# Decoder layer with folded linear self-attention, masked cross-attention and gated feed-forward

A Trainium2 kernel in raw Bass, and a series of changes to it. Each change is traced through the code, then its result is given.

`context_and_gram` streams the rows of `x` through a four-deep ring, splits each tile into high and low parts, and accumulates one Gram matrix per batch in PSUM with three matmuls per product; it also projects the context into `kt` and `vn`. `fold` copies those by DMA into head-wise blocks of `k_both` and `v_both`, and turns the softmax-free self-attention into one matrix per batch, `m_hi` and `m_lo`, with a row `c_row`. `attend` runs 16 groups of 256 tokens, eight units each, and overlaps the scores, softmax, transposes and value products of one group with the self-attention and queries of the next. `feed` applies the output projection and the gated feed-forward part from scratch tensors in DRAM. Inside each of these parts the order between engines comes from hand-written semaphores: `Count` for running totals and `Signal` for per-group counts that start one group ahead.

## The inputs

The reference program's inputs, by name, type and shape:

~~~text
x: float32 [2, 2048, 512]
ctx_1024: float32 [2, 154, 512]
mask_Bx1xSxS2_ik1: int32 [2, 1, 2048, 154]
L0_attn_w_qkv: float32 [1536, 512]
L0_attn_b_qkv: float32 [1536]
L0_attn_w_o: float32 [512, 512]
L0_attn_b_o: float32 [512]
L0_xattn_W_q: float32 [512, 512]
L0_xattn_b_q: float32 [512]
L0_xattn_W_k: float32 [512, 512]
L0_xattn_b_k: float32 [512]
L0_xattn_W_v: float32 [512, 512]
L0_xattn_b_v: float32 [512]
L0_xattn_W_o: float32 [512, 512]
L0_xattn_b_o: float32 [512]
L0_ffn_W_r: float32 [512, 512]
L0_ffn_W_k: float32 [512, 512]
L0_ffn_W_v: float32 [512, 512]
L0_ffn_mu_r: float32 [512]
L0_ffn_mu_k: float32 [512]
~~~

## The kernel

This version passes the check below. Parts that the changes do not touch are left out, as marked.

~~~python
import numpy as np
import concourse.bass as bass
from concourse import mybir
from concourse.alu_op_type import AluOpType as ALU
F32 = mybir.dt.float32
F32R = mybir.dt.float32r
I32 = mybir.dt.int32
ACT = mybir.ActivationFunctionType
P = 128
B, S, D = 2, 2048, 512
KT = D // P
CTX = 154
HEADS, DK = 16, D // 16
HPG = P // DK
HG = HEADS // HPG
GK = HPG * CTX
HALF = GK // 2
CH = -(-GK // P)
SELF_DH = 64
GT = 256
TPG = GT // P
NG = B * S // GT
UNITS = HG * TPG
EPS = 1e-5
SCALE = float(DK) ** -0.5
NEG = -float(2.0 ** 100)
HUGE = 3.0e38
COLS = ("self_bq", "self_bv", "cross_bq", "cross_bk", "mu_r", "mu_k")
FEED_WEIGHTS = ("cross_wo", "ffn_wk", "ffn_wr", "ffn_wv")
ROWS = ("self_bk", "self_bv_row", "self_bo", "cross_bv", "cross_bo")
class Signal:
    def __init__(self, nc, ctx, name, per, producer, step=1, done=0):
        self.sem = ctx.enter_context(nc.semaphore(name))
        self.per, self.step = per, step
        producer.sem_inc(self.sem, (1 + done) * per * step)
    def by(self, instruction):
        instruction.then_inc(self.sem, self.step)
    def wait(self, engine, n, k):
        engine.wait_ge(self.sem, (n * self.per + (self.per + k)) * self.step)
class Count:
    def __init__(self, nc, ctx, name, step=1):
        self.sem, self.n, self.step = ctx.enter_context(nc.semaphore(name)), 0, step
    def did(self, instruction):
        instruction.then_inc(self.sem, self.step)
        self.n += self.step
        return self.n
    def wait(self, engine, value=None):
        engine.wait_ge(self.sem, self.n if value is None else value)
class Map:
    def __init__(self, nc):
        self.nc, self.at, self.end = nc, -(-nc.sbuf_base // 32) * 32, nc.sbuf_usable_end
    def place(self, name, shape, dtype=F32):
        size = 4 * int(np.prod(shape[1:]))
        t = self.nc.alloc_sbuf_tensor_at(name, list(shape), dtype, offset=self.at)
        self.at += -(-size // 32) * 32
        assert self.at <= self.end, (name, self.at, self.end)
        return t
    def pair(self, name, shape):
        return self.place(name + "_hi", shape, F32R), self.place(name + "_lo", shape, F32R)
    def joined_pair(self, name, shape, axis):
        both = self.place(name, shape[:axis] + [2] + shape[axis:], F32R)
        half = lambda i: both[(slice(None),) * axis + (i,)]
        return both, half(0), half(1)
def f32(ap):
    return ap.bitcast(F32)
def three_pass(pe, out, sta, mov, first=True, last=True):
    pe.matmul(out, sta[0], mov[0], start=first, stop=False, skip_group_check=True)
    pe.matmul(out, sta[0], mov[1], start=False, stop=False, skip_group_check=True)
    return pe.matmul(out, sta[1], mov[0], start=False, stop=last, skip_group_check=True)
def context_and_gram(nc, io, mem, kv, col_sb, gram, fold_w, m_base):
    from contextlib import ExitStack
    x_sum, k_both, v_both = kv[4:]
    sp, act, pe, dve, pool = nc.sync, nc.scalar, nc.tensor, nc.vector, nc.gpsimd
    rows_of = [(r, min(P, B * CTX - r)) for r in range(0, B * CTX, P)]
    RING = 4
    with ExitStack() as ctx:
        ctx_t = mem.place("ctx_t", [P, KT, B * CTX])
        w_k = mem.place("w_k_raw", [P, KT, D])
        w_v = mem.place("w_v_raw", [P, KT, D])
        bv_row = mem.place("cross_bv_row", [P, D])
        v_raw = mem.place("v_raw", [P, len(rows_of), D])
        x_in = [mem.place(f"x_in{i}", [P, D]) for i in range(RING)]
        x_hi = [mem.place(f"x_hi{i}", [P, D], F32R) for i in range(RING)]
        x_lo = [mem.place(f"x_lo{i}", [P, D], F32R) for i in range(RING)]
        assert mem.at <= m_base
        mem.at = m_base
        kt, kt_hi, kt_lo = mem.joined_pair("kt", [P, KT, B * CTX], 1)
        vn, vn_hi, vn_lo = mem.joined_pair("vn", [P, len(rows_of), D], 2)
        block = ctx.enter_context(nc.Block())
        loads = [Count(nc, ctx, f"ctx_load{i}", 16) for i in range(5)]
        weights_in = Count(nc, ctx, "fold_weights_in", 16)
        mm = Count(nc, ctx, "ctx_mm")
        on_dve = Count(nc, ctx, "ctx_dve")
        on_act = Count(nc, ctx, "ctx_act")
        zeroed = Count(nc, ctx, "kv_zeroed")
        alone = ctx.enter_context(nc.semaphore("alone_gram"))
        def stands_alone(engine):
            engine.sem_inc(alone, 1)
        sum_zero = zeroed.did(pool.memset(x_sum[:], 0.0))
        for t in (v_both, k_both):
            zeroed.did(pool.memset(f32(t[:]), 0.0))
        PASSES = S // P // RING
        x_here = [Signal(nc, ctx, f"x_here{i}", 1, sp, 16) for i in range(RING)]
        split_hi = Signal(nc, ctx, "gram_hi", RING, act)
        split_lo = Signal(nc, ctx, "gram_lo", RING, dve)
        summed = Signal(nc, ctx, "gram_sum", RING, pool)
        used = Signal(nc, ctx, "gram_mm", RING, pe)
        def gram_load(n):
            for t in range(RING):
                split_lo.wait(sp, n - 1, t + 1)
                summed.wait(sp, n - 1, t + 1)
                stands_alone(sp)
                x_here[t].by(sp.dma_start(x_in[t][:], io["x_rows"][bass.ds((n * RING + t) * P, P), :]))
        def gram_pass(b, n, first, last):
            for t in range(RING):
                x_here[t].wait(act, n, 1)
                used.wait(act, n - 1, t + 1)
                split_hi.by(act.activation(x_hi[t][:], x_in[t][:], ACT.Copy))
                split_hi.wait(dve, n, t + 1)
                used.wait(dve, n - 1, t + 1)
                split_lo.by(dve.tensor_tensor(x_lo[t][:], x_in[t][:], f32(x_hi[t][:]), ALU.subtract))
                x_here[t].wait(pool, n, 1)
                summed.wait(pool, n, t)
                summed.by(pool.tensor_tensor(x_sum[:, b, :], x_sum[:, b, :], x_in[t][:], ALU.add))
                split_lo.wait(pe, n, t + 1)
                for i in range(KT):
                    c0 = min(i * P, D - 2 * P)
                    cols = slice(i * P, (i + 1) * P)
                    m = three_pass(pe, gram[b][i][:, c0:D], (x_hi[t][:, cols], x_lo[t][:, cols]),
                                   (x_hi[t][:, c0:D], x_lo[t][:, c0:D]),
                                   first=first and t == 0, last=last and t == RING - 1)
                used.by(m)
        gram_load(0)
        x_here[0].wait(act, 0, 1)
        loads[0].did(act.dma_start(ctx_t[:], io["ctx_cols"].rearrange("(k p) n -> p k n", p=P)))
        loads[1].did(act.dma_start(w_v[:], io["cross_wv"].rearrange("(k p) n -> p k n", p=P)))
        loads[2].did(act.dma_start(w_k[:], io["cross_wk"].rearrange("(k p) n -> p k n", p=P)))
        loads[3].did(act.dma_start(bv_row[:], io["rows"][3:4, :].broadcast_to([P, D])))
        loads[4].did(act.dma_start(col_sb[:], io["cols"]))
        zeroed.wait(pool, sum_zero)
        gram_pass(0, 0, True, False)
        loads[0].wait(pe)
        loads[1].wait(pe)
# ... lines 144 to 162 left out
        loads[4].wait(dve)
        bk = col_sb[:, 3 * KT:4 * KT]
        for m4 in range(KT):
            bank = gram[1][(m4 - 1) % KT]
            if m4:
                on_dve.wait(pe, v_read[m4 - 1])
            for k in range(KT):
                m = pe.matmul(bank[:, 0:B * CTX], w_k[:, k, m4 * P:(m4 + 1) * P], ctx_t[:, k, :],
                              start=(k == 0), stop=(k == KT - 1))
            done = mm.did(m)
            mm.wait(act, done)
            hi = on_act.did(act.activation(kt_hi[:, m4, :], bank[:, 0:B * CTX], ACT.Identity,
                                           bias=bk[:, m4:m4 + 1]))
            on_act.wait(dve, hi)
            k_done = on_dve.did(dve.scalar_tensor_tensor(kt_lo[:, m4, :], bank[:, 0:B * CTX],
                                                         bk[:, m4:m4 + 1], f32(kt_hi[:, m4, :]),
                                                         ALU.add, ALU.subtract))
        with nc.Fori(1, PASSES - 1) as n:
            gram_load(n)
            gram_pass(0, n, False, False)
        gram_load(PASSES - 1)
        gram_pass(0, PASSES - 1, False, True)
        gram_load(PASSES)
        on_dve.wait(pe, k_done)
        gram_pass(1, PASSES, True, False)
        weights_in.did(act.dma_start(fold_w["self_wv"][:], io["self_wv"].rearrange("(k p) n -> p k n", p=P)))
        with nc.Fori(PASSES + 1, 2 * PASSES - 1) as n:
            gram_load(n)
            gram_pass(1, n, False, False)
        gram_load(2 * PASSES - 1)
        gram_pass(1, 2 * PASSES - 1, False, True)
        weights_in.wait(sp)
    placements = []
    for j in range(HPG):
        for b in range(B):
            key = 0
            while key < CTX:
                row, flat = b * CTX + key, j * CTX + key
                n = min(CTX - key, P - row % P, P - flat % P)
                placements.append((
                    v_both[flat % P:flat % P + n, b, flat // P]
                    .rearrange("p x g f -> p (x g) f")[:, :, j * DK:(j + 1) * DK],
                    vn[row % P:row % P + n, row // P]
                    .rearrange("p x (g f) -> p (x g) f", g=HG)[:, :, j * DK:(j + 1) * DK]))
                key += n
# ... lines 208 to 212 left out
def fold(nc, io, mem, kv, col_sb, gram, psum8, fold_w, m_out, c_row, w_q_raw, placements, early):
    from contextlib import ExitStack
    x_sum = kv[4]
    m_hi, m_lo = m_out
    wq_hi, wq_lo, x_in, xt_hi, xt_lo = early
    ident, ones = io["ident"], io["ones"]
    sp, act, pe, dve, pool = nc.sync, nc.scalar, nc.tensor, nc.vector, nc.gpsimd
    with ExitStack() as ctx:
# ... lines 221 to 226 left out
        bq_wide = mem.place("bq_wide", [P, KT, P])
        ctx.enter_context(nc.Block())
        rows_in = Count(nc, ctx, "self_rows_in", 16)
        wq_in = Count(nc, ctx, "cross_wq_in", 16)
        x_here = Count(nc, ctx, "first_x_in", 16)
        placed = Count(nc, ctx, "kv_placed", 16)
        weights_in = {name: Count(nc, ctx, name + "_in", 16) for name in ("self_wk", "self_wo", "self_wq")}
        mm = Count(nc, ctx, "fold_mm")
        dv = Count(nc, ctx, "fold_dve")
        ac = Count(nc, ctx, "fold_act")
        pz = Count(nc, ctx, "fold_pool")
        for name, c in weights_in.items():
            c.did(sp.dma_start(fold_w[name][:], io[name].rearrange("(k p) n -> p k n", p=P)))
        for r in range(3):
            rows_in.did(sp.dma_start(rows[:, r, :], io["rows"][r:r + 1, :].broadcast_to([P, D])))
        wq_in.did(sp.dma_start(w_q_raw[:], io["cross_wq"].rearrange("(k p) n -> p k n", p=P)))
        for dst, src in placements:
            placed.did(sp.dma_start(f32(dst), f32(src)))
        pz.did(pool.memset(kv_t[:], 0.0))
        g_done = []
        for b in range(B):
            for i in range(KT):
                c0 = min(i * P, D - 2 * P)
                if i % 2:
                    g_done.append((ac, ac.did(act.activation(g[:, b, i, c0:D], gram[b][i][:, c0:D], ACT.Copy))))
                else:
                    g_done.append((dv, dv.did(dve.tensor_copy(g[:, b, i, c0:D], gram[b][i][:, c0:D]))))
        for k in range(KT):
            bq = dv.did(dve.tensor_scalar(bq_wide[:, k, :], ones[:], col_sb[:, k:k + 1], None, ALU.mult))
        lower = [(i, j) for i in range(KT) for j in range(i) if j * P < min(i * P, D - 2 * P)]
        for c, v in g_done:
            c.wait(pe, v)
# ... lines 259 to 265 left out
        for b in range(B):
            for n, (i, j) in enumerate(lower):
                bank = psum8[2 * b + 1] if n < KT else psum8[4 + b]
                m = pe.transpose(bank[:, (n % KT) * P:(n % KT + 1) * P], g[:, b, j, i * P:(i + 1) * P], ident[:])
            mirrored[b] = mm.did(m)
        g_whole, s_done = {}, {}
# ... lines 272 to 285 left out
        def next_bank():
            n = order[turn[0] % 8]
            turn[0] += 1
            if n in last_read:
                c, v = last_read[n]
                c.wait(pe, v)
            return n, psum8[n]
# ... lines 293 to 367 left out
        for b in range(B):
            ac.wait(pe, u_done[b])
            dv.wait(pe, bq)
            n, bank = next_bank()
            for q in range(KT):
                m = pe.matmul(bank[:], bq_wide[:, q, :], g[:, b, q, :], start=(q == 0), stop=(q == KT - 1))
            v = mm.did(m)
            mm.wait(dve, v)
            last_read[n] = (dv, dv.did(dve.tensor_tensor(c_row[:, b, :], bank[:], rows[:, 2, :], ALU.add)))
        placed.wait(act)
        placed.wait(dve)
        weights_in["self_wq"].wait(pe)
        for b in range(B):
            for i in range(KT):
                n, bank = next_bank()
                for q in range(KT):
                    m = pe.matmul(bank[:], w_q[:, q, i * P:(i + 1) * P], g[:, b, q, :],
                                  start=(q == 0), stop=(q == KT - 1))
                v = mm.did(m)
                mm.wait(act, v)
                copied = ac.did(act.activation(t[:, b, i, :], bank[:], ACT.Copy))
                last_read[n] = (ac, copied)
                ac.wait(dve, copied)
                eye = dv.did(dve.tensor_tensor(t[:, b, i, i * P:(i + 1) * P], t[:, b, i, i * P:(i + 1) * P],
                                               ident[:], ALU.add))
                dv.wait(act, eye)
                hi = ac.did(act.activation(m_hi[:, b, i, :], t[:, b, i, :], ACT.Copy))
                ac.wait(dve, hi)
                dv.did(dve.tensor_tensor(m_lo[:, b, i, :], t[:, b, i, :], f32(m_hi[:, b, i, :]), ALU.subtract))
def attend(nc, io, mem, kv, col_sb, psum, m_in, c_row, early, scratch, feed_raw, feed_raw_in):
    from contextlib import ExitStack
    k_hi, k_lo, v_hi, v_lo = kv[:4]
    m_hi, m_lo = m_in
    ident = io["ident"]
    x1_dram, o_dram = scratch
    sp, act, pe, dve, pool = nc.sync, nc.scalar, nc.tensor, nc.vector, nc.gpsimd
    BUFS = 4
    LEAD = 3
    with ExitStack() as ctx:
        wq_hi, wq_lo, x_in, xt_hi, xt_lo = early
        x1 = mem.place("x1", [P, TPG, D])
        x1t_hi, x1t_lo = mem.pair("x1t", [P, KT, GT])
        q = mem.place("q", [P, HG, 2, GT], F32R)
        prob = [mem.place(f"prob{i}", [P, CH * P]) for i in range(BUFS)]
        out_t = mem.place("out_t", [P, HG, GT])
        mask_in = mem.place("mask_in", [P, TPG, CTX], I32)
        mask_add = [mem.place(f"mask_add{i}", [P, TPG, CTX]) for i in range(B)]
        stats = mem.place("stats", [P, TPG, 6])
        moments = mem.place("moments", [P, TPG, 2])
        var_eps = mem.place("var_eps", [P, TPG])
        rstd = mem.place("rstd", [P, TPG])
        neg_half = mem.place("neg_half", [P, TPG])
        row_min = mem.place("row_min", [P, BUFS, HPG])
        row_sum = mem.place("row_sum", [P, BUFS, HPG])
        row_inv = mem.place("row_inv", [P, BUFS, HPG])
        pt = [mem.pair(f"prob_t{i}", [P, CH, GT]) for i in range(2)]
        ctx.enter_context(nc.Block())
        setup = Count(nc, ctx, "attend_constants")
        alone = ctx.enter_context(nc.semaphore("alone_attend"))
        sig = lambda name, per, eng, step=1, done=0: Signal(nc, ctx, name, per, eng, step, done)
        x_here = sig("x_here", 1, sp, 16, 1)
        x_hi_ok, x_lo_ok = sig("x_hi_ok", 1, act, 1, 1), sig("x_lo_ok", 1, pool, 1, 1)
# ... lines 430 to 441 left out
        def stands_alone(engine):
            engine.sem_inc(alone, 1)
        def token0(b, j):
            return j * GT + b * S
# ... lines 446 to 450 left out
        def load_x(n, b, j):
            x_hi_ok.wait(sp, n - 1, 1)
            x_lo_ok.wait(sp, n - 1, 1)
            stands_alone(sp)
            x_here.by(sp.dma_start(x_in[:], io["x_cols"].rearrange("(k p) n -> p k n", p=P)
                                   [:, :, bass.ds(token0(b, j), GT)]))
        def load_mask(n, b, j):
            mask_ok.wait(sp, n - 1, 1)
            stands_alone(sp)
            mask_here.by(sp.dma_start(mask_in[:], io["mask"][bass.ds(token0(b, j), GT), :]
                                      .rearrange("(t p) c -> p t c", p=P)))
        def split_x(n):
            x_here.wait(act, n, 1)
            y_mm.wait(act, n - 1, TPG)
            x_hi_ok.by(act.activation(xt_hi[:], x_in[:], ACT.Copy))
            x_hi_ok.wait(pool, n, 1)
            y_mm.wait(pool, n - 1, TPG)
            x_lo_ok.by(pool.tensor_tensor(xt_lo[:], x_in[:], f32(xt_hi[:]), ALU.subtract))
        def make_mask(n, b):
            mask_here.wait(dve, n, 1)
            if not (isinstance(n, int) and n == 0):
                s_min.wait(dve, n - B, UNITS)
            mask_ok.by(dve.tensor_scalar(mask_add[b][:], mask_in[:], 0.0, NEG, ALU.is_equal, ALU.mult))
        def y_product(n, b, t):
            if t == 0:
                q_lo_ok.wait(pe, n - 1, 2)
                x_hi_ok.wait(pe, n, 1)
                x_lo_ok.wait(pe, n, 1)
            else:
                y_read.wait(pe, n, t)
            for k in range(KT):
                cols = slice(t * P, (t + 1) * P)
                m = three_pass(pe, psum["next"][:], (xt_hi[:, k, cols], xt_lo[:, k, cols]),
                               (m_hi[:, b, k, :], m_lo[:, b, k, :]), first=(k == 0), last=(k == KT - 1))
            y_mm.by(m)
        def y_finish(n, b, t):
            y_mm.wait(dve, n, t + 1)
            if t == 0:
                tr_mm.wait(dve, n - 1, TPG)
                x1_kept.wait(dve, n - 1, 1)
            y_read.by(dve.tensor_tensor(x1[:, t, :], psum["next"][:], c_row[:, b, :], ALU.add))
            y_read.wait(dve, n, t + 1)
            y_stat.by(dve.bn_stats(stats[:, t, :], x1[:, t, :]))
            y_stat.wait(dve, n, t + 1)
            stands_alone(dve)
            y_mom.by(dve.bn_aggr(moments[:, t, :], stats[:, t, :]))
            if t == TPG - 1:
                y_mom.wait(dve, n, TPG)
                y_rstd.wait(dve, n - 1, 1)
                y_var.by(dve.tensor_scalar(var_eps[:], moments[:, :, 1], EPS, None, ALU.add))
                y_var.wait(pool, n, 1)
                x1_ok.wait(pool, n - 1, TPG)
                y_rstd.by(pool.tensor_tensor(rstd[:], var_eps[:], neg_half[:], ALU.pow))
        def x1_finish(n, b, j):
            y_rstd.wait(dve, n, 1)
            for t in range(TPG):
                x1_ok.by(dve.tensor_scalar(x1[:, t, :], x1[:, t, :], moments[:, t, 0:1], rstd[:, t:t + 1],
                                           ALU.subtract, ALU.mult))
            x1_ok.wait(sp, n, TPG)
            stands_alone(sp)
            x1_kept.by(sp.dma_start(x1_dram[bass.ds(token0(b, j), GT), :].rearrange("(t p) d -> p t d", p=P), x1[:]))
        def x1_transpose(n, t):
            bank = psum["next"] if t == 0 else psum["value"]
            x1_ok.wait(pe, n, t + 1)
            if t == 0:
                y_read.wait(pe, n, TPG)
            else:
                o_read.wait(pe, n - 1, 1)
            for k in range(KT):
                m = pe.transpose(bank[:, k * P:(k + 1) * P], x1[:, t, k * P:(k + 1) * P], ident[:])
            tr_mm.by(m)
        def x1t_split(n, t):
            bank = (psum["next"] if t == 0 else psum["value"])[:].rearrange("p (k n) -> p k n", k=KT)
            cols = slice(t * P, (t + 1) * P)
            tr_mm.wait(act, n, t + 1)
            q_mm.wait(act, n - 1, 2)
            x1t_hi_ok.by(act.activation(x1t_hi[:, :, cols], bank, ACT.Copy))
            x1t_hi_ok.wait(dve, n, t + 1)
            x1t_lo_ok.by(dve.tensor_tensor(x1t_lo[:, :, cols], bank, f32(x1t_hi[:, :, cols]), ALU.subtract))
        def q_product(n, h):
            if h == 0:
                x1t_lo_ok.wait(pe, n, TPG)
            else:
                q_lo_ok.wait(pe, n, h)
            for i in range(2):
                cols = slice((2 * h + i) * P, (2 * h + i + 1) * P)
                for k in range(KT):
                    m = three_pass(pe, psum["next"][:, i * GT:(i + 1) * GT], (wq_hi[:, k, cols], wq_lo[:, k, cols]),
                                   (x1t_hi[:, k, :], x1t_lo[:, k, :]), first=(k == 0), last=(k == KT - 1))
            q_mm.by(m)
        def q_split(n, h):
            q_mm.wait(act, n, h + 1)
            s_mm.wait(act, n - 1, UNITS * (h + 1) // 2)
            bq = col_sb[:, 2 * KT:3 * KT]
            piece = [(2 * h + i, pair, slice(pair * P // 2, (pair + 1) * P // 2),
                      slice(i * GT, (i + 1) * GT)) for i in range(2) for pair in range(2)]
            for g, pair, rows, cols in piece:
                m = act.activation(q[rows, g, pair, :], psum["next"][rows, cols], ACT.Identity, bias=bq[rows, g:g + 1])
            q_hi_ok.by(m)
            q_hi_ok.wait(dve, n, h + 1)
            for g, pair, rows, cols in piece:
                other = slice((1 - pair) * P // 2, (2 - pair) * P // 2)
                m = dve.scalar_tensor_tensor(q[other, g, pair, :], psum["next"][rows, cols], bq[rows, g:g + 1],
                                             f32(q[rows, g, pair, :]), ALU.add, ALU.subtract)
            q_lo_ok.by(m)
        def scores(n, b, u):
            g, t = divmod(u, TPG)
            bank = psum["scores"]
            if u % (UNITS // 2) == 0:
                q_lo_ok.wait(pe, n, 1 + u // (UNITS // 2))
            s_min.wait(pe, n, u)
            cols = slice(t * P, (t + 1) * P)
            for keys in (k_hi, k_lo):
                for h in range(2):
                    m = pe.matmul(bank[:, h, 0:HALF], q[:, g, h, cols], keys[:, b, g, h * HALF:(h + 1) * HALF],
                                  start=keys is k_hi, stop=keys is k_lo, skip_group_check=True)
            s_mm.by(m)
        def masked_min(n, b, u):
            t, buf = u % TPG, u % BUFS
            if u == 0:
                mask_ok.wait(dve, n, 1)
            s_mm.wait(dve, n, u + 1)
            t_mm.wait(dve, n, u + 1 - BUFS)
            stands_alone(dve)
            for h in range(HPG):
                m = dve.tensor_tensor_reduce(prob[buf][:, h * CTX:(h + 1) * CTX],
                                             psum["scores"][:, h // 2, (h % 2) * CTX:(h % 2 + 1) * CTX],
                                             mask_add[b][:, t, :], -SCALE, HUGE, ALU.add, ALU.min,
                                             row_min[:, buf, h:h + 1])
            s_min.by(m)
        def exponentials(n, u):
            buf = u % BUFS
            s_min.wait(act, n, u + 1)
            for h in range(HPG):
                keys = prob[buf][:, h * CTX:(h + 1) * CTX]
                m = act.activation(keys, keys, ACT.Exp, bias=row_min[:, buf, h:h + 1], scale=-1.0,
                                   accum_out=row_sum[:, buf, h:h + 1])
            p_exp.by(m)
        def normalise(n, u):
            buf = u % BUFS
            p_exp.wait(dve, n, u + 1)
            p_inv.by(dve.reciprocal(row_inv[:, buf, :], row_sum[:, buf, :]))
            keys = prob[buf][:, 0:GK].rearrange("p (h c) -> p h c", h=HPG)
            p_inv.wait(pool, n, u + 1)
            p_norm.by(pool.tensor_tensor(keys, keys, row_inv[:, buf, :].unsqueeze(2).broadcast_to([P, HPG, CTX]),
                                         ALU.mult))
        def transposes(n, u):
            p_norm.wait(pe, n, u + 1)
            t_lo_ok.wait(pe, n, u - 1)
            for c in range(CH):
                m = pe.transpose(psum["turned"][u % 2][:, c * P:(c + 1) * P], prob[u % BUFS][:, c * P:(c + 1) * P], ident[:])
            t_mm.by(m)
        def transposed_split(n, u):
            g, t = divmod(u, TPG)
            hi, lo = (x[:, :, t * P:(t + 1) * P] for x in pt[g % 2])
            src = psum["turned"][u % 2][:, 0:CH * P].rearrange("p (c n) -> p c n", c=CH)
            t_mm.wait(act, n, u + 1)
            pv_mm.wait(act, n, g - 1)
            t_hi_ok.by(act.activation(hi, src, ACT.Copy))
            t_hi_ok.wait(dve, n, u + 1)
            t_lo_ok.by(dve.tensor_tensor(lo, src, f32(hi), ALU.subtract))
        def values(n, b, g, next_group):
            t_lo_ok.wait(pe, n, (g + 1) * TPG)
            o_read.wait(pe, n, g)
            if g == 1 and next_group:
                x1t_lo_ok.wait(pe, n + 1, TPG)
            hi, lo = pt[g % 2]
            for c in range(CH):
                m = three_pass(pe, psum["value"][:, 0:GT], (v_hi[:, b, c, g, :], v_lo[:, b, c, g, :]),
                               (hi[:, c, :], lo[:, c, :]), first=(c == 0), last=(c == CH - 1))
            pv_mm.by(m)
            pv_mm.wait(act, n, g + 1)
            if g == 0:
                o_kept.wait(act, n - 1, 1)
            o_read.by(act.activation(out_t[:, g, :], psum["value"][:, 0:GT], ACT.Copy))
        def store_values(n, b, j):
            o_read.wait(sp, n, HG)
            stands_alone(sp)
            o_kept.by(sp.dma_start(o_dram.rearrange("(g p) n -> p g n", p=P)[:, :, bass.ds(token0(b, j), GT)], out_t[:]))
        def unit(n, b, u, ahead):
            if u < UNITS:
                return n, b, u
            return (n + 1, (b + 1) % B, u - UNITS) if ahead else None
        def step(n, b, j, u, ahead, ahead2):
            b1, j1 = (b + 1) % B, j + (b + 1) // B
            if ahead and u == 1:
                y_finish(n + 1, b1, 0)
            transposes(n, u)
            if ahead and u == 2:
                y_finish(n + 1, b1, 1)
            if ahead2 and u == 6:
                split_x(n + 2)
            if ahead and u == 7:
                q_product(n + 1, 1)
            transposed_split(n, u)
            if ahead and u == 4:
                make_mask(n + 1, b1)
            if u == 6:
                values(n, b, 2, ahead)
            if (x := unit(n, b, u + LEAD, ahead)) is not None:
                scores(*x)
                masked_min(*x)
            if (x := unit(n, b, u + LEAD - 1, ahead)) is not None:
                exponentials(x[0], x[2])
                normalise(x[0], x[2])
            if ahead:
                if u < TPG:
                    y_product(n + 1, b1, u)
                if u == 2:
                    x1_finish(n + 1, b1, j1)
                if u == 3:
                    for t in range(TPG):
                        x1_transpose(n + 1, t)
                    for t in range(TPG):
                        x1t_split(n + 1, t)
                if u == 4:
                    q_product(n + 1, 0)
                    q_split(n + 1, 0)
                if u == 7:
                    q_split(n + 1, 1)
            if u in (2, 4, 7):
                values(n, b, (2, 4, 6, 7).index(u), ahead)
            if u == UNITS - 1:
                store_values(n, b, j)
        def group(n, b, j, ahead, ahead2):
            b1, j1 = (b + 1) % B, j + (b + 1) // B
            if ahead:
                load_mask(n + 1, b1, j1)
            if ahead2:
                load_x(n + 2, b, j + 1)
            for u in range(UNITS):
                step(n, b, j, u, ahead, ahead2)
        load_mask(0, 0, 0)
        load_x(1, 1, 0)
        make_mask(0, 0)
        for t in range(TPG):
            y_product(0, 0, t)
            y_finish(0, 0, t)
        split_x(1)
        x1_finish(0, 0, 0)
        for t in range(TPG):
            x1_transpose(0, t)
            x1t_split(0, t)
        q_product(0, 0)
        q_split(0, 0)
        q_product(0, 1)
        for u in range(LEAD):
            if u == LEAD - 1:
# ... lines 699 to 715 left out
def feed(nc, io, mem, col_sb, psum8, scratch, raw, raw_in, out):
# ... lines 717 to 721 left out
    with ExitStack() as ctx:
# ... lines 723 to 745 left out
        alone = ctx.enter_context(nc.semaphore("alone_feed"))
# ... lines 747 to 762 left out
        def stands_alone(engine):
            engine.sem_inc(alone, 1)
        def token0(b, j):
            return j * GT + b * S
        def load(n, b, j):
            ot_lo_ok.wait(sp, n - 1, 1)
            stands_alone(sp)
            o_here.by(sp.dma_start(o_in[:], o_dram.rearrange("(g p) n -> p g n", p=P)[:, :, bass.ds(token0(b, j), GT)]))
            o_read.wait(sp, n - 1, TPG)
            stands_alone(sp)
            x1_here.by(sp.dma_start(x1_in[:], x1_dram[bass.ds(token0(b, j), GT), :].rearrange("(t p) d -> p t d", p=P)))
        def take_in(n):
            o_here.wait(act, n, 1)
            o_mm.wait(act, n - 1, TPG)
            ot_hi_ok.by(act.activation(ot[0][:], o_in[:], ACT.Copy))
            ot_hi_ok.wait(pool, n, 1)
            o_mm.wait(pool, n - 1, TPG)
            ot_lo_ok.by(pool.tensor_tensor(ot[1][:], o_in[:], f32(ot[0][:]), ALU.subtract))
        def add_bias(n):
            x1_here.wait(pool, n, 1)
            x1_bo.by(pool.tensor_tensor(x1_in[:], x1_in[:], bo_row[:].unsqueeze(1).broadcast_to([P, TPG, D]), ALU.add))
        def row_product(bank, sta, weight, t):
            cols = slice(t * P, (t + 1) * P)
            for k in range(KT):
                m = three_pass(pe, bank[:], (sta[0][:, k, cols], sta[1][:, k, cols]),
                               (w[weight][0][:, k, :], w[weight][1][:, k, :]), first=(k == 0), last=(k == KT - 1))
            return m
        def moments(key, n, t, rows):
            st, mo, var, rs = norm[key]
            s = ln[key]
# ... lines 793 to 796 left out
            if t == TPG - 1:
# ... lines 798 to 802 left out
                s["rstd"].by(pool.tensor_tensor(rs[:], var[:], neg_half[:], ALU.pow))
        def normalise(key, n, rows):
            _, mo, _, rs = norm[key]
            ln[key]["rstd"].wait(dve, n, 1)
            for t in range(TPG):
                ln[key]["done"].by(dve.tensor_scalar(rows[:, t, :], rows[:, t, :], mo[:, t, 0:1], rs[:, t:t + 1],
                                                     ALU.subtract, ALU.mult))
        def o_product(n, t):
            ot_lo_ok.wait(pe, n, 1)
            o_read.wait(pe, n - 1, t + 1)
            o_mm.by(row_product(o_bank[t], ot, "cross_wo", t))
# ... lines 814 to 822 left out
        def turn(n, b, t):
            ln[2]["done"].wait(pe, n, t + 1)
            tr_read.wait(pe, n - 1, t + 1)
            for k in range(KT):
                m = pe.transpose(tr_bank[t][:, k * P:(k + 1) * P], x2[b][:, t, k * P:(k + 1) * P], ident[:])
            tr_mm.by(m)
        def turned(n, b, t):
            tr_mm.wait(act, n, t + 1)
            carried.wait(act, n, 1)
            tr_read.by(act.activation(x2t[b][:, :, 1 + t * P:1 + (t + 1) * P],
                                      tr_bank[t][:].rearrange("p (k n) -> p k n", k=KT), ACT.Copy))
        def carry(n, b):
            mix_ok["r"].wait(dve, n - 1, 1)
            carried.by(dve.tensor_copy(x2t[b][:, :, 0:1], x2t[b][:, :, GT:GT + 1]))
# ... lines 837 to 853 left out
        def blend_low(n, g):
            eng = dve if g == "k" else pool
            mix_hi[g].wait(eng, n, 1)
            mix_lo[g].by(eng.tensor_tensor(mix[g][1][:], mixed[g][:], f32(mix[g][0][:]), ALU.subtract))
# ... lines 858 to 881 left out
        def r_product(n, t):
            mix_lo["r"].wait(pe, n, 1)
            v_read.wait(pe, n - 1, t + 1)
            r_mm.by(row_product(rv_bank[t], mix["r"], "ffn_wr", t))
        def r_gate(n, t):
            r_mm.wait(act, n, t + 1)
            v_read.wait(act, n - 1, t + 1)
            r_read.by(act.activation(gate[:, t, :], rv_bank[t][:], ACT.Tanh, scale=0.5))
        def v_product(n, t):
            ka_lo.wait(pe, n, 2)
            r_read.wait(pe, n, t + 1)
            v_mm.by(row_product(rv_bank[t], ka, "ffn_wv", t))
# ... lines 894 to 902 left out
        def store(n, b, j):
            ln[3]["done"].wait(sp, n, TPG)
            stands_alone(sp)
            out_kept.by(sp.dma_start(out[bass.ds(token0(b, j), GT), :].rearrange("(t p) d -> p t d", p=P), y3[:]))
        def group(n, b, j, ahead, ahead2):
            b1 = (b + 1) % B
            k_product(n, 0)
            k_finish(n, 0)
            if ahead:
                for t in range(TPG):
                    o_product(n + 1, t)
                    o_finish(n + 1, b1, t)
            if ahead2:
                load(n + 2, b, j + 1)
            k_product(n, 1)
            if ahead:
                normalise(2, n + 1, x2[b1])
                carry(n + 1, b1)
            k_finish(n, 1)
            r_product(n, 0)
            if ahead:
                for t in range(TPG):
                    turn(n + 1, b1, t)
                    turned(n + 1, b1, t)
            r_gate(n, 0)
            r_product(n, 1)
            if ahead2:
                take_in(n + 2)
                add_bias(n + 2)
            r_gate(n, 1)
            if ahead:
                blend(n + 1, b1, "k")
            v_product(n, 0)
            v_finish(n, b, 0)
            if ahead:
                blend_low(n + 1, "k")
            v_product(n, 1)
            v_finish(n, b, 1)
            if ahead:
                blend(n + 1, b1, "r")
                blend_low(n + 1, "r")
            normalise(3, n, y3)
            store(n, b, j)
# ... lines 946 to 955 left out
        def weight_high(name):
            raw_in[name].wait(act)
            w_hi_ok[name].did(act.activation(w[name][0][:], raw[name][:], ACT.Copy))
        def weight_low(name):
            raw_in[name].wait(dve)
            w_hi_ok[name].wait(dve)
            w_lo_ok[name].did(dve.tensor_tensor(w[name][1][:], raw[name][:], f32(w[name][0][:]), ALU.subtract))
            w_lo_ok[name].wait(pe)
# ... lines 964 to 991 left out
def decoder_layer(nc, io, out):
    from contextlib import ExitStack
    x1_dram = nc.dram_tensor("x1_scratch", (B * S, D), F32, kind="Internal").ap()
    o_dram = nc.dram_tensor("o_scratch", (D, B * S), F32, kind="Internal").ap()
# ... lines 996 to 1015 left out
    with ExitStack() as ctx:
        made = Count(nc, ctx, "consts")
        ctx.enter_context(nc.Block())
        zero = made.did(pool.memset(ident[:], 0.0))
        made.wait(pool, zero)
        made.did(pool.affine_select(out=ident[:], in_=ident[:], compare_op=ALU.not_equal, fill=1.0, base=0,
                                    pattern=[[-1, P]], channel_multiplier=1))
        made.did(pool.memset(ones[:], 1.0))
    io = {**io, "ident": ident, "ones": ones}
    with ExitStack() as ctx:
        banks = [ctx.enter_context(nc.psum_tensor(f"bank{i}", [P, D], F32)) for i in range(8)]
        gram = [banks[0:4], banks[4:8]]
        top = mem.end
        m_base = (top - 2 * B * KT * D * 4) // 32 * 32
        placements = context_and_gram(nc, io, mem, kv, col_sb, gram, fold_w, m_base)
        mem.at = m_base
        m_hi, m_lo = mem.pair("m", [P, B, KT, D])
        mem.at = m_base - KT * D * 4
        w_q_raw = mem.place("w_q_raw", [P, KT, D])
        mem.at, mem.end = kept_fold, m_base - KT * D * 4
        fold(nc, io, mem, kv, col_sb, gram, banks, fold_w, (m_hi, m_lo), c_row, w_q_raw, placements,
             early)
    with ExitStack() as outer:
        feed_raw_in = {name: Count(nc, outer, name + "_in", 16) for name in FEED_WEIGHTS}
        with ExitStack() as ctx:
            scores = ctx.enter_context(nc.psum_tensor("scores", [P, 2, D], F32))
            turned = [ctx.enter_context(nc.psum_tensor(f"turned{i}", [P, 2 * D], F32)) for i in range(2)]
            value = ctx.enter_context(nc.psum_tensor("value", [P, D], F32))
            nxt = ctx.enter_context(nc.psum_tensor("next", [P, D], F32))
            mem.at, mem.end = m_base, top
            feed_raw = {name: mem.place(name + "_raw", [P, KT, D]) for name in FEED_WEIGHTS}
            mem.at, mem.end = behind_early, m_base
            attend(nc, io, mem, kv, col_sb, {"scores": scores, "turned": turned, "value": value, "next": nxt},
                   (m_hi, m_lo), c_row, early, (x1_dram, o_dram), feed_raw, feed_raw_in)
        with ExitStack() as ctx:
            banks = [ctx.enter_context(nc.psum_tensor(f"feed_bank{i}", [P, D], F32)) for i in range(8)]
            mem.at, mem.end = keep, m_base
            feed(nc, io, mem, col_sb, banks, (x1_dram, o_dram), feed_raw, feed_raw_in, out)
def kernel(**inputs):
    import concourse.bacc as bacc
    from concourse.bass_utils import run_bass_kernel_spmd
    a = {k: np.asarray(v) for k, v in inputs.items()}
    flat = np.ascontiguousarray
    heads = D // SELF_DH
    by_head = lambda w: w.reshape((3, SELF_DH, heads) + w.shape[1:]).swapaxes(1, 2).reshape((3, D) + w.shape[1:])
    w_q, w_k, w_v = by_head(a["L0_attn_w_qkv"])
    b_q, b_k, b_v = by_head(a["L0_attn_b_qkv"])
# ... lines 1063 to 1066 left out
    arrays = {
        "x_rows": flat(a["x"].reshape(B * S, D)),
        "x_cols": flat(a["x"].reshape(B * S, D).T),
        "ctx_cols": flat(a["ctx_1024"].reshape(B * CTX, D).T),
        "mask": flat(a["mask_Bx1xSxS2_ik1"].reshape(B * S, CTX)),
        "cols": flat(np.concatenate([cols[c].reshape(KT, P).T for c in COLS], axis=1)),
        "rows": flat(np.stack([rows[r] for r in ROWS])),
        "self_wq": flat(w_q), "self_wk": flat(w_k.T), "self_wv": flat(w_v.T), "self_wo": flat(a["L0_attn_w_o"].T),
# ... lines 1075 to 1079 left out
    io = {n: nc.dram_tensor(n, v.shape, mybir.dt.from_np(v.dtype), kind="ExternalInput").ap() for n, v in arrays.items()}
    out = nc.dram_tensor("out", (B * S, D), F32, kind="ExternalOutput").ap()
# ... lines 1082 to 1085 left out
~~~

## The check

Each version is built for the chip and then run in the instruction-level simulator with its race detector on. The run must end, and the outputs must be finite and agree with the reference within bounds. A version can fail by a data race (a PSUM bank conflict among them), a semaphore race, a deadlock, NaN or inf, wrong values, a read of memory that it has not written, or a refusal by the build. The simulator fills memory that was never written with NaN and refuses most reads of bytes that still belong to an earlier tile.

## Change 1, to the kernel above

This one passes the check and is taken as given; some later changes start from it.

~~~diff
--- before.py
+++ after.py
@@ -374,8 +374,6 @@
             v = mm.did(m)
             mm.wait(dve, v)
             last_read[n] = (dv, dv.did(dve.tensor_tensor(c_row[:, b, :], bank[:], rows[:, 2, :], ALU.add)))
-        placed.wait(act)
-        placed.wait(dve)
         weights_in["self_wq"].wait(pe)
         for b in range(B):
             for i in range(KT):
@@ -394,6 +392,7 @@
                 hi = ac.did(act.activation(m_hi[:, b, i, :], t[:, b, i, :], ACT.Copy))
                 ac.wait(dve, hi)
                 dv.did(dve.tensor_tensor(m_lo[:, b, i, :], t[:, b, i, :], f32(m_hi[:, b, i, :]), ALU.subtract))
+        placed.wait(sp)
 def attend(nc, io, mem, kv, col_sb, psum, m_in, c_row, early, scratch, feed_raw, feed_raw_in):
     from contextlib import ExitStack
     k_hi, k_lo, v_hi, v_lo = kv[:4]
@@ -403,6 +402,7 @@
     sp, act, pe, dve, pool = nc.sync, nc.scalar, nc.tensor, nc.vector, nc.gpsimd
     BUFS = 4
     LEAD = 3
+    VALUES_AT = (2, 4, 5, 7)
     with ExitStack() as ctx:
         wq_hi, wq_lo, x_in, xt_hi, xt_lo = early
         x1 = mem.place("x1", [P, TPG, D])
@@ -555,10 +555,10 @@
             q_lo_ok.by(m)
         def scores(n, b, u):
             g, t = divmod(u, TPG)
-            bank = psum["scores"]
+            bank = psum["scores"][u % 2]
             if u % (UNITS // 2) == 0:
                 q_lo_ok.wait(pe, n, 1 + u // (UNITS // 2))
-            s_min.wait(pe, n, u)
+            s_min.wait(pe, n, u - 1)
             cols = slice(t * P, (t + 1) * P)
             for keys in (k_hi, k_lo):
                 for h in range(2):
@@ -574,7 +574,7 @@
             stands_alone(dve)
             for h in range(HPG):
                 m = dve.tensor_tensor_reduce(prob[buf][:, h * CTX:(h + 1) * CTX],
-                                             psum["scores"][:, h // 2, (h % 2) * CTX:(h % 2 + 1) * CTX],
+                                             psum["scores"][u % 2][:, h // 2, (h % 2) * CTX:(h % 2 + 1) * CTX],
                                              mask_add[b][:, t, :], -SCALE, HUGE, ALU.add, ALU.min,
                                              row_min[:, buf, h:h + 1])
             s_min.by(m)
@@ -596,14 +596,14 @@
                                          ALU.mult))
         def transposes(n, u):
             p_norm.wait(pe, n, u + 1)
-            t_lo_ok.wait(pe, n, u - 1)
+            t_lo_ok.wait(pe, n, u)
             for c in range(CH):
-                m = pe.transpose(psum["turned"][u % 2][:, c * P:(c + 1) * P], prob[u % BUFS][:, c * P:(c + 1) * P], ident[:])
+                m = pe.transpose(psum["turned"][:, c * P:(c + 1) * P], prob[u % BUFS][:, c * P:(c + 1) * P], ident[:])
             t_mm.by(m)
         def transposed_split(n, u):
             g, t = divmod(u, TPG)
             hi, lo = (x[:, :, t * P:(t + 1) * P] for x in pt[g % 2])
-            src = psum["turned"][u % 2][:, 0:CH * P].rearrange("p (c n) -> p c n", c=CH)
+            src = psum["turned"][:, 0:CH * P].rearrange("p (c n) -> p c n", c=CH)
             t_mm.wait(act, n, u + 1)
             pv_mm.wait(act, n, g - 1)
             t_hi_ok.by(act.activation(hi, src, ACT.Copy))
@@ -633,43 +633,41 @@
             return (n + 1, (b + 1) % B, u - UNITS) if ahead else None
         def step(n, b, j, u, ahead, ahead2):
             b1, j1 = (b + 1) % B, j + (b + 1) // B
-            if ahead and u == 1:
-                y_finish(n + 1, b1, 0)
             transposes(n, u)
-            if ahead and u == 2:
-                y_finish(n + 1, b1, 1)
-            if ahead2 and u == 6:
-                split_x(n + 2)
-            if ahead and u == 7:
-                q_product(n + 1, 1)
+            if ahead:
+                if u == 1:
+                    y_finish(n + 1, b1, 0)
+                if u == 2:
+                    y_finish(n + 1, b1, 1)
             transposed_split(n, u)
-            if ahead and u == 4:
+            if u + LEAD == UNITS and ahead:
                 make_mask(n + 1, b1)
-            if u == 6:
-                values(n, b, 2, ahead)
             if (x := unit(n, b, u + LEAD, ahead)) is not None:
                 scores(*x)
                 masked_min(*x)
             if (x := unit(n, b, u + LEAD - 1, ahead)) is not None:
                 exponentials(x[0], x[2])
                 normalise(x[0], x[2])
+            if u == 2 and ahead:
+                x1_finish(n + 1, b1, j1)
             if ahead:
                 if u < TPG:
                     y_product(n + 1, b1, u)
-                if u == 2:
-                    x1_finish(n + 1, b1, j1)
                 if u == 3:
-                    for t in range(TPG):
-                        x1_transpose(n + 1, t)
-                    for t in range(TPG):
-                        x1t_split(n + 1, t)
+                    x1_transpose(n + 1, 0)
+                    x1_transpose(n + 1, 1)
+                    x1t_split(n + 1, 0)
+                    x1t_split(n + 1, 1)
                 if u == 4:
                     q_product(n + 1, 0)
                     q_split(n + 1, 0)
-                if u == 7:
+                if u == 6:
+                    q_product(n + 1, 1)
                     q_split(n + 1, 1)
-            if u in (2, 4, 7):
-                values(n, b, (2, 4, 6, 7).index(u), ahead)
+            if u in VALUES_AT:
+                values(n, b, VALUES_AT.index(u), ahead)
+            if u == 3 and ahead2:
+                split_x(n + 2)
             if u == UNITS - 1:
                 store_values(n, b, j)
         def group(n, b, j, ahead, ahead2):
@@ -1038,14 +1036,14 @@
     with ExitStack() as outer:
         feed_raw_in = {name: Count(nc, outer, name + "_in", 16) for name in FEED_WEIGHTS}
         with ExitStack() as ctx:
-            scores = ctx.enter_context(nc.psum_tensor("scores", [P, 2, D], F32))
-            turned = [ctx.enter_context(nc.psum_tensor(f"turned{i}", [P, 2 * D], F32)) for i in range(2)]
+            pairs = [ctx.enter_context(nc.psum_tensor(f"scores{i}", [P, 2, D], F32)) for i in range(2)]
+            turned = ctx.enter_context(nc.psum_tensor("turned", [P, 2 * D], F32))
             value = ctx.enter_context(nc.psum_tensor("value", [P, D], F32))
             nxt = ctx.enter_context(nc.psum_tensor("next", [P, D], F32))
             mem.at, mem.end = m_base, top
             feed_raw = {name: mem.place(name + "_raw", [P, KT, D]) for name in FEED_WEIGHTS}
             mem.at, mem.end = behind_early, m_base
-            attend(nc, io, mem, kv, col_sb, {"scores": scores, "turned": turned, "value": value, "next": nxt},
+            attend(nc, io, mem, kv, col_sb, {"scores": pairs, "turned": turned, "value": value, "next": nxt},
                    (m_hi, m_lo), c_row, early, (x1_dram, o_dram), feed_raw, feed_raw_in)
         with ExitStack() as ctx:
             banks = [ctx.enter_context(nc.psum_tensor(f"feed_bank{i}", [P, D], F32)) for i in range(8)]
~~~

## Change 2, on top of change 1

~~~diff
--- before.py
+++ after.py
@@ -374,6 +374,8 @@
             v = mm.did(m)
             mm.wait(dve, v)
             last_read[n] = (dv, dv.did(dve.tensor_tensor(c_row[:, b, :], bank[:], rows[:, 2, :], ALU.add)))
+        placed.wait(act)
+        placed.wait(dve)
         weights_in["self_wq"].wait(pe)
         for b in range(B):
             for i in range(KT):
@@ -392,7 +394,6 @@
                 hi = ac.did(act.activation(m_hi[:, b, i, :], t[:, b, i, :], ACT.Copy))
                 ac.wait(dve, hi)
                 dv.did(dve.tensor_tensor(m_lo[:, b, i, :], t[:, b, i, :], f32(m_hi[:, b, i, :]), ALU.subtract))
-        placed.wait(sp)
 def attend(nc, io, mem, kv, col_sb, psum, m_in, c_row, early, scratch, feed_raw, feed_raw_in):
     from contextlib import ExitStack
     k_hi, k_lo, v_hi, v_lo = kv[:4]
~~~

The change moves the wait on `placed` from `sp` at the end of `fold` to `act` and `dve` ahead of the loop that writes `m_hi` and `m_lo`. Two things are to be checked: whether every write over the memory of `kt` and `vn` comes after the placement DMAs' reads, and whether `attend`'s reads of `k_both` and `v_both` are ordered after the placements' writes.

`kt` and `vn` start at `m_base` and take 9,856 and 12,288 bytes of a partition, 22,144 together. `m_hi` and `m_lo` start at the same `m_base` with 16,384 bytes each, so `m_hi` covers `kt` and the head of `vn`, and `m_lo` covers the rest. `w_q_raw` ends at `m_base`, and `mem.end` keeps the other buffers of `fold` below it. `act` alone writes `m_hi`, `dve` alone `m_lo`, and each first waits for `placed.n`, 16 for every placement issued. The Trainium skill's page on DMA says the full count means all data has landed, so every source read is over. The issuing loop on `sp` waits for neither engine, so no circle forms.

`scores` reads the keys on `pe` behind `q_lo_ok`, and `values` reads behind `t_lo_ok`. DVE instructions raise both, and they follow `placed.wait(dve)` in that engine's in-order stream. `Signal.wait` asks for `per + k` at `n = 0` where the preset gives `per`, so a real increment is needed. Both reads come after the placements.

Verdict: it passes the check.

Result: the version passed the check.

## Change 3, on top of change 1

~~~diff
--- before.py
+++ after.py
@@ -392,7 +392,6 @@
                 hi = ac.did(act.activation(m_hi[:, b, i, :], t[:, b, i, :], ACT.Copy))
                 ac.wait(dve, hi)
                 dv.did(dve.tensor_tensor(m_lo[:, b, i, :], t[:, b, i, :], f32(m_hi[:, b, i, :]), ALU.subtract))
-        placed.wait(sp)
 def attend(nc, io, mem, kv, col_sb, psum, m_in, c_row, early, scratch, feed_raw, feed_raw_in):
     from contextlib import ExitStack
     k_hi, k_lo, v_hi, v_lo = kv[:4]
~~~

The change removes the wait on `placed` by `sp` at the end of `fold`, and leaves the issue of the placement DMAs as it was. Two things are to be checked: whether all placement writes to `k_both` and `v_both` have landed before `scores` and `values` read them, and whether the placement reads of `kt` and `vn` finish before `m_hi` and `m_lo` are written there.

The placements are issued on `sp` in `fold`, and `load_mask(0, 0, 0)` in `attend` issues a later DMA on that queue. Its `mask_in` has 128 partitions, so it runs on all 16 engines. The Trainium skill's page on DMA says that a semaphore increment lands only after every earlier write from its engine. `dve` passes `mask_here.wait(dve, n, 1)` in `make_mask(0, 0)` before it raises `q_lo_ok` for `scores` or `t_lo_ok` for `values`. The placed data has landed by both.

The removed line stood on `sp`, behind the loop in which `act` and `dve` write `m_hi` and `m_lo`. It never held those writes back, so the diff leaves their order alone.

What remains is the semaphore itself. `placed.did` puts an increment of 16 on each placement, and the removed line waited for their sum. The program now ends without an engine that has waited for those increments of `kv_placed`, which the detector treats as a semaphore race. The check's rule is what is broken.

Verdict: it fails with a semaphore race.

Result: the version failed with a semaphore race.

~~~text
SemaphoreRace: The program ends on core 0 but no engine of the core is ordered after these semaphore increments. Wait for each on core 0 before the program ends (a plain Pool drain also waits for Pool's own DMAs):
  semaphore $123 kv_placed: SP (I-1115) (incremented it to 32), SP (I-1116) (incremented it to 48), SP (I-1117) (incremented it to 64), 33 more, and last SP (I-1151) (incremented it to 608)
~~~

## Change 4, to the kernel above

~~~diff
--- before.py
+++ after.py
@@ -236,12 +236,10 @@
         ac = Count(nc, ctx, "fold_act")
         pz = Count(nc, ctx, "fold_pool")
         for name, c in weights_in.items():
-            c.did(sp.dma_start(fold_w[name][:], io[name].rearrange("(k p) n -> p k n", p=P)))
+            c.did(act.dma_start(fold_w[name][:], io[name].rearrange("(k p) n -> p k n", p=P)))
         for r in range(3):
             rows_in.did(sp.dma_start(rows[:, r, :], io["rows"][r:r + 1, :].broadcast_to([P, D])))
         wq_in.did(sp.dma_start(w_q_raw[:], io["cross_wq"].rearrange("(k p) n -> p k n", p=P)))
-        for dst, src in placements:
-            placed.did(sp.dma_start(f32(dst), f32(src)))
         pz.did(pool.memset(kv_t[:], 0.0))
         g_done = []
         for b in range(B):
@@ -374,8 +372,6 @@
             v = mm.did(m)
             mm.wait(dve, v)
             last_read[n] = (dv, dv.did(dve.tensor_tensor(c_row[:, b, :], bank[:], rows[:, 2, :], ALU.add)))
-        placed.wait(act)
-        placed.wait(dve)
         weights_in["self_wq"].wait(pe)
         for b in range(B):
             for i in range(KT):
~~~

The change issues the `self_wk`, `self_wo` and `self_wq` loads from `act` instead of `sp`, and removes from `fold` the placement DMAs and the waits on `placed`. Two things are to be checked: whether `k_both` and `v_both` hold the blocks of `kt` and `vn` when `attend` reads them, and whether each use of `fold_w` is still ordered after its load by `weights_in`.

`context_and_gram` sets `k_both` and `v_both` to zero with `pool.memset(f32(t[:]), 0.0)`, while its context projections go to `kt_hi`, `kt_lo` and `vn`. The `placements` list holds only pairs of views. The copies were made by `placed.did(sp.dma_start(f32(dst), f32(src)))` under `for dst, src in placements:`, and the diff deletes both lines. `fold` still takes `placements` but copies none of them, so `attend` meets the zeros. In `scores` every product with a zero key is 0, so `masked_min` sees the mask alone and `normalise` gives equal weight to all the keys it keeps. `values` multiplies those weights by zero values: `out_t` is 0, and `store_values` writes zeros for every token.

Each moved load keeps its own `Count`: `c.did` adds 16 on the same semaphore, and `weights_in["self_wq"].wait(pe)` still waits for it. Which queue issues a load does not change what its full count means, so this place holds. Nothing hangs or races over `placed`, which is neither raised nor awaited. The layer ends with the cross-attention of every token missing, and its values are wrong.

Verdict: it gives wrong values.

Result: the version gave wrong values.

~~~text
output 0 (2, 2048, 512): relative error 5.171e-01 (under 2e-2 is asked for); farthest at (0, 522, 82): -1.1754159927368164 for 1.2662007808685303
~~~

## Change 5, on top of change 2

~~~diff
--- before.py
+++ after.py
@@ -654,11 +654,13 @@
             if ahead:
                 if u < TPG:
                     y_product(n + 1, b1, u)
+                if u == 2:
+                    x1_finish(n + 1, b1, j1)
                 if u == 3:
-                    x1_transpose(n + 1, 0)
-                    x1_transpose(n + 1, 1)
-                    x1t_split(n + 1, 0)
-                    x1t_split(n + 1, 1)
+                    for t in range(TPG):
+                        x1_transpose(n + 1, t)
+                    for t in range(TPG):
+                        x1t_split(n + 1, t)
                 if u == 4:
                     q_product(n + 1, 0)
                     q_split(n + 1, 0)
~~~

The change adds a call of `x1_finish` at `u == 2` inside the `ahead` block of `step`, and writes the `x1_transpose` and `x1t_split` calls as loops over `TPG`. Two things are to be checked: whether `x1` is normalised once per group, with `x1_ok` and `x1_kept` advancing as their waits assume, and whether the loops keep the order in which `next` and `value` are filled and read.

The version it starts from already calls `x1_finish(n + 1, b1, j1)` under `if u == 2 and ahead:`, just above the block. At `u == 2` the test `u < TPG` is false, since `TPG` is 2, so nothing stands between that call and the added one. DVE receives four `tensor_scalar` instructions: `x1[:, 0, :]`, `x1[:, 1, :]`, then both again. The second `y_rstd.wait(dve, n, 1)` asks for the value the first already passed, and `dve` does not wait for `x1_ok` in between. The third instruction therefore reads `x1[:, 0, :]`, written by the first, with no semaphore between them. The Trainium skill's page on VectorE says its pipeline flush does not make a same-engine read-after-write safe. It measured that one instruction in between removes the stale read on the chip, but the detector asks for a semaphore.

The diff holds more faults: `x1_ok` rises by 4 where waits count 2, rows are normalised twice, and the second call may write `x1` while `sp` stores it. The third instruction reads before it writes, so its read is met first.

The loops issue transposes 0 and 1, then splits 0 and 1, exactly as the four calls did; `next` and `value` keep their order. The version has a data race on `x1`.

Verdict: it fails with a data race.

Result: the version failed with a data race.

~~~text
RaceCondition: Single-core race (core 0)
READ(x1_1542) without proper synchronization with prior op WRITE(x1_1542) which is DVE instruction #192, but this READ is only synchronized with DVE instructions through #181.
Prior Instruction I-2118 : DVE TensorScalarPtr wait:S[y_rstd]>=R[DVE_tmp_2115] out=[dt.float32@x1_1542_set:[[1024, 128], [1, 512]]] in=[dt.float32@x1_1542_set:[[1024, 128], [1, 512]], dt.float32@moments_1555_set:[[4, 128], [1, 1]], dt.float32@rstd_1557_set:[[2, 128], [1, 1]]] op0=AluOpType.subtract reverse0=False op1=AluOpType.mult reverse1=False apply_transpose=False is_tensor_scalar_addr=False is_scalar_tensor_tensor=False is_tensor_tensor_scan=False negate_second_output=False  update:S[x1_ok]++1
[cut]
~~~
